# A change to a kernel

A Trainium2 kernel in raw Bass. Each change is traced through the code before it is run; then its result is given, and at the end why.

## The inputs

From the reference program:

~~~python
kernel_name = 'mk_conv_preact_d4_conv_nchw128_r2_8325ff'
~~~

The reference program's inputs, by name, type and shape:

~~~text
x: float32 [4, 64, 48, 48]
L0_conv_dw_w: float32 [64, 1, 3, 3]
L0_conv_dw_b: float32 [64]
L0_conv_ln_g: float32 [64]
L0_conv_ln_b: float32 [64]
L0_conv_w_off: float32 [64, 72]
L0_conv_b_off: float32 [72]
L0_conv_w_mask: float32 [64, 36]
L0_conv_b_mask: float32 [36]
L0_conv_w_in: float32 [64, 64]
L0_conv_b_in: float32 [64]
L0_conv_w_out: float32 [64, 64]
L0_conv_b_out: float32 [64]
L0_conv_bn_g: float32 [64]
L0_conv_bn_b: float32 [64]
L0_conv_bn_mean: float32 [64]
L0_conv_bn_var: float32 [64]
L1_conv_off_w0: float32 [18, 64, 3, 3]
L1_conv_off_b0: float32 [18]
L1_conv_dw0: float32 [64, 64, 3, 3]
L1_conv_db0: float32 [64]
L1_conv_off_w1: float32 [18, 64, 3, 3]
L1_conv_off_b1: float32 [18]
L1_conv_dw1: float32 [64, 64, 3, 3]
L1_conv_db1: float32 [64]
L1_conv_wg_w1: float32 [8, 128]
L1_conv_wg_b1: float32 [8]
L1_conv_wg_w2: float32 [2, 8]
L1_conv_wg_b2: float32 [2]
L1_conv_gp_w1: float32 [32, 64]
L1_conv_gp_b1: float32 [32]
L1_conv_gp_w2: float32 [32, 32]
L1_conv_gp_b2: float32 [32]
L1_conv_gp_w3: float32 [64, 32]
L1_conv_gp_b3: float32 [64]
L1_conv_cr_w: float32 [64, 64]
L1_conv_cr_b: float32 [64]
L2_conv_w1: float32 [32, 64]
L2_conv_b1: float32 [32]
L2_conv_a1: float32 []
L2_conv_w2: float32 [32, 64]
L2_conv_b2: float32 [32]
L2_conv_a2: float32 []
L2_conv_wa: float32 [64, 64]
L2_conv_ba: float32 [64]
L2_conv_aa: float32 []
L3_conv_W1: float32 [32, 64]
L3_conv_b1: float32 [32]
L3_conv_W2: float32 [36864, 32]
L3_conv_b2: float32 [36864]
~~~

## The kernel

This version passes the check below. Parts that the changes do not touch are left out, as marked.

~~~python
import concourse.bass as bass
from concourse import mybir
from contextlib import ExitStack, contextmanager
F32 = mybir.dt.float32
U32 = mybir.dt.uint32
ALU = mybir.AluOpType
ACT = mybir.ActivationFunctionType
AX = mybir.AxisListType
NB, C, HH, WW = 4, 64, 48, 48
PIX = HH * WW
COLS = 2 * PIX
PT = 128
# ... lines 13 to 17 left out
IH, IW = 4, 6
WH, WX = IH + 6, IW + 6
KW = WH * WX
TAPS = 9
G = 4
ROWS = 8
CH = ROWS * WW
CPI = HH // ROWS
# ... lines 26 to 30 left out
S1 = 2 * TAPS
# ... lines 32 to 36 left out
        self.eng, self.sem, self.off, self.n = eng, sem, 0, 0
# ... lines 38 to 43 left out
        before, self.off, self.n = self.n, self.n + i * per, 0
# ... lines 45 to 47 left out
def signal(k, name):
    k["signals"].append(k["nc"].alloc_semaphore(name))
# ... lines 50 to 60 left out
    loads = []
# ... lines 62 to 78 left out
        for lo in (0, PW - 3):
# ... lines 80 to 94 left out
        def _(sp):
            for h in range(2):
                for b2 in range(2):
                    sp.dma_start(t_x[64 * h:64 * h + 64, PIX * b2:PIX * b2 + PIX],
                                 d["x"][2 * h + b2].rearrange("c y x -> c (y x)")).then_inc(x_loaded, 16)
            sp.dma_start(k["pairm"][:, :], d["pairm"]).then_inc(x_loaded, 16)
            sp.wait_ge(x_loaded, 16 * 5)
        @block.gpsimd
        def _(pool):
            for name in ("wom", "win", "wout", "crT", "waT", "offw", "l2w", "xp"):
                ins = pool.memset(k[name + "_flat"], 0.0)
            pool.memset(k["arena"][:, 0:3 * PW * C // 4], 0.0)
            pool.memset(k["eps"][:, :], 1e-5)
            pool.memset(k["ones"][:, :], 1.0).then_inc(cleared, 1)
            pool.wait_ge(cleared, 1)
# ... lines 110 to 116 left out
        def _(act):
            act.activation(k["bn"][:, 0:1], k["vec"][:, VC["bn_var"]:VC["bn_var"] + 1], ACT.Sqrt,
                           bias=k["eps"][:, 0:1]).then_inc(rooted, 1)
# ... lines 120 to 134 left out
def group_norm(nc, k, tag, padded, loads=()):
    ctx = k["ctx"]
    x, xn, xp, st = k["x"], k["xn"], k["xp"], k["stats"]
    ps = k["psum"]
# ... lines 139 to 146 left out
    loaded = signal(k, tag + "_loaded")
# ... lines 148 to 162 left out
        def _(pe):
            pe.wait_ge(sums, 1)
            pe.matmul(ps[:, 0:2], k["pairm"][:, :], st[:, 0:2], start=True, stop=True).then_inc(mean_ps, 1)
            pe.wait_ge(squares, 2)
            pe.matmul(ps[:, 512:514], k["pairm"][:, :], st[:, 6:8], start=True, stop=True).then_inc(var_ps, 1)
# ... lines 168 to 182 left out
            def _(sp):
                for dst, src in loads:
                    sp.dma_start(dst, src).then_inc(loaded, 16)
                sp.wait_ge(loaded, 16 * len(loads))
# ... lines 187 to 190 left out
    ctx, ps, xp, xn = k["ctx"], k["psum"], k["xp"], k["xn"]
    big = k["work0"]
    conv, cent, sq, root, inv, z, gel, xs = (big[:, CH * i:CH * i + CH] for i in range(8))
    xq = k["xproj"]
    S = {n: signal(k, "off0_" + n) for n in
         ("conv_ps", "conv", "mean_ps", "cent", "sq", "var_ps", "root", "z", "gelu", "om_ps", "om",
          "proj_ps", "proj", "steps", "cleared")}
# ... lines 198 to 277 left out
        def _(pool):
            pool.memset(xq.rearrange("p b y x -> p (b y x)"), 0.0).then_inc(S["cleared"], 1)
def window_counts(nc, k, om):
    ctx, ps, st = k["ctx"], k["psum"], k["small"]
    S = {n: signal(k, "wide_" + n) for n in ("top", "turned", "steps", "flag")}
    with nc.Block() as block:
        @block.vector
        def _(v):
            step = Chain(v, S["steps"])
            v.tensor_reduce(st[:, 0:1], om[:, :, 0:2 * MG], AX.XY, ALU.max, apply_absolute_value=True)\
                .then_inc(S["top"], 1)
            v.wait_ge(S["turned"], 1)
            step(v.tensor_reduce(st[0:1, 1:2], ps[0:1, 0:128], AX.X, ALU.max))
            v.tensor_scalar(k["flag"][:, :], st[0:1, 1:2], 1.0, None, ALU.is_gt).then_inc(S["flag"], 1)
        @block.tensor
        def _(pe):
            pe.wait_ge(S["top"], 1)
            pe.transpose(ps[0:1, 0:128], st[:, 0:1], k["ident"][:, :]).then_inc(S["turned"], 1)
W = 5
def window_weights(nc, k, om, hp, hn, A, parts, rest, tmp):
    ctx = k["ctx"]
    S = {n: signal(k, "ww_" + n) for n in
         ("shifted", "exped", "steps", "hats", "ready", "prod", "used", "a", "part", "cleared")}
# ... lines 301 to 307 left out
    hats = [hn3, off, hp3]
# ... lines 309 to 315 left out
    POOLED = (1, 4, 7)
    with nc.Block() as block:
# ... lines 318 to 339 left out
        def _(v):
# ... lines 341 to 356 left out
            for n in range(9):
# ... lines 358 to 367 left out
                add = v.tensor_tensor(dst, dst, src.rearrange("p n x y -> p n y x"), ALU.add)
# ... lines 369 to 382 left out
    ps, xq, x = k["psum"], k["xproj"], k["x"]
    BF = mybir.dt.bfloat16
    S = {n: signal(k, "wt_" + n) for n in
         ("turned", "at", "spread", "prod", "sum1", "sum2", "acc", "gated", "gate", "added")}
# ... lines 387 to 391 left out
    p_y = ps[:, 2560:2560 + CH]
    prod = [[pr[:, (W * u + v) * CH:(W * u + v + 1) * CH] for v in range(W)] for u in range(W)]
    yb = [tail[:, CH * i:CH * i + CH] for i in range(2)]
    def walk(eng, chunk):
        chunk(0, 0, 0, True, False)
        with eng.Fori(0, CPI - 1) as i:
            chunk(0, i + 1, i + 1, False, False)
        with eng.Fori(0, CPI - 1) as i:
            chunk(1, i, i + CPI, False, False)
        chunk(1, CPI - 1, 2 * CPI - 1, False, True)
# ... lines 402 to 415 left out
            def keep(n, u):
                act.wait_ge(S["turned"], n * W + (u + 1))
                act.activation(att[0:R, CH * u:CH * u + CH], p_t[u % 2], ACT.Copy).then_inc(S["at"], 1)
# ... lines 419 to 465 left out
            pe.sem_inc(S["at"], 1)
# ... lines 467 to 494 left out
def pixels_out(nc, k, tag, window, buf, loads=()):
    ps = k["psum"]
    TP, NTP = 2 * PW, ROWS // 2
    xs = [buf[:, ROWS * PW * i:ROWS * PW * i + ROWS * PW] for i in range(2)]
    at = 2 * ROWS * PW
    pp = [buf[0:TP, at + NTP * 128 * i:at + NTP * 128 * (i + 1)] for i in range(2)]
    p_x = [ps[0:TP, 512 * i:512 * i + NTP * 128] for i in range(2)]
    S = {n: signal(k, tag + "_" + n) for n in ("xs", "turned", "pp", "stored0", "stored1", "loaded", "xs0")}
# ... lines 503 to 532 left out
        def _(act):
            for b2, r, n, par in turns(act):
                act.wait_ge(S["turned"], n + 2)
                act.wait_ge(S[f"stored{par}"], (n + (1 - par)) * 16)
                act.activation(pp[par], p_x[par], ACT.Copy).then_inc(S["pp"], 1)
# ... lines 538 to 554 left out
def quads(nc, k, tag, groups):
    ctx = k["ctx"]
    A = k["arena"]
    n = C // groups
    rows = [A[0:2 * TR, 3200 * i:3200 * i + 3200].rearrange("p (x c) -> p x c", c=C) for i in range(2)]
    T = A[0:2 * TR, 6400:6400 + TR * 4 * C]
    T6 = T.rearrange("p (x g q n) -> p x g q n", g=groups, q=4, n=n)
    cleared = signal(k, tag + "_cleared")
    loaded = signal(k, tag + "_loaded")
    spread = signal(k, tag + "_spread")
# ... lines 565 to 573 left out
        def _(pool):
            pool.memset(A[0:2 * TR, 0:6400], 0.0).then_inc(cleared, 1)
            for bb in range(2):
                pool.wait_ge(loaded, NL * (bb + 1))
                if bb:
                    pool.wait_ge(stored, 16 * bb)
                copy(pool, pool.tensor_copy, 0).then_inc(spread, 1)
        @block.scalar
        def _(act):
            for bb in range(2):
                act.wait_ge(loaded, NL * (bb + 1))
                if bb:
                    act.wait_ge(stored, 16 * bb)
                copy(act, lambda o, i: act.activation(o, i, ACT.Copy), 1).then_inc(spread, 1)
        @block.vector
        def _(v):
            for bb in range(2):
                v.wait_ge(loaded, NL * (bb + 1))
                if bb:
                    v.wait_ge(stored, 16 * bb)
                for q in (2, 3):
                    copy(v, v.tensor_copy, q).then_inc(spread, 1)
# ... lines 596 to 662 left out
            def _(act):
                act.wait_ge(shifted, 1)
                fl = mask[:, 0:M, :].rearrange("p t n -> p (t n)")
                act.activation(fl, fl, ACT.Exp).then_inc(exped, 1)
def sample(nc, k, tag, idx, frac, mask, ns, xfirst, row, first):
    ctx, ps = k["ctx"], k["psum"]
    A = k["arena"]
    gat = [A[:, ns * row * i:ns * row * (i + 1)].rearrange("p (s n) -> p s n", s=ns) for i in range(2)]
    at = 2 * ns * row
    w4 = A[:, at:at + 2 * ns * 4].rearrange("p (h s q) -> p h s q", h=2, q=4)
    at += 8 * ns
    S = {n: signal(k, f"{tag}_{n}") for n in
         ("idx0", "idx1", "got0", "got1", "turn", "summed0", "summed1", "turned", "turned_sb",
          "taken", "prod", "act", "add", "steps", "steps_act")}
# ... lines 677 to 685 left out
    def tile(i, h):
        return bass.ds(i * 2 + h, 1)
    with nc.Block() as block:
# ... lines 689 to 701 left out
        def _(v):
# ... lines 703 to 707 left out
            with v.Fori(0, NT) as i, step.body(i, per, NT):
# ... lines 709 to 738 left out
                if first:
                    v.wait_ge(S["act"], i + 1)
                    xs = k["x"][:, bass.ds(i * PT, PT)]
                    v.tensor_tensor(yb[:, 0:128], yb[:, 0:128], yb[:, 128:256], ALU.mult).then_inc(S["prod"], 1)
                    v.wait_ge(S["prod"], i + 1)
                    v.tensor_tensor(xs, xs, yb[:, 0:128], ALU.add).then_inc(S["add"], 1)
# ... lines 745 to 757 left out
                act.sem_inc(S["add"], 1)
# ... lines 759 to 767 left out
        else:
            sc = k["sc"]
# ... lines 770 to 795 left out
NO1 = 2 * S1
R3 = 3 * NO1
K3 = R3 + 1
def offsets1(nc, k, raw, o3, w):
    ps, xp = k["psum"], k["xp"]
    NP = CPI // 2
    y = [[w[0:R3, CH * (2 * h + c):CH * (2 * h + c) + CH] for c in range(2)] for h in range(2)]
    hi = [[w[0:R3, CH * 4 + CH // 2 * (2 * h + c):CH * 4 + CH // 2 * (2 * h + c + 1)].bitcast(mybir.dt.bfloat16)
           for c in range(2)] for h in range(2)]
    S = {n: signal(k, "off1_" + n) for n in ("conv_ps", "raw", "rep_ps", "y", "hi", "dropped", "o3", "ones")}
    p_c = [[ps[:, 512 * (2 * par + h):512 * (2 * par + h) + CH] for h in range(2)] for par in range(2)]
    p_y = [[ps[0:R3, 512 * (4 + 2 * h + c):512 * (4 + 2 * h + c) + CH] for c in range(2)] for h in range(2)]
# ... lines 808 to 810 left out
    with nc.Block() as block:
# ... lines 812 to 820 left out
                    pool.tensor_copy(o3[0:R3, cols], y[h][c]).then_inc(S["o3"], 1)
        @block.tensor
        def _(pe):
            def conv(b2, i, n):
# ... lines 825 to 833 left out
            def spread(b2, i, n):
                pe.wait_ge(S["raw"], 2 * (n + 1))
                if n:
                    pe.wait_ge(S["y"], 4 * n)
                for h, c in four:
                    mm = pe.matmul(p_y[h][c], k["rep1"][64 * c:64 * c + 64, :], raws[64 * c:64 * c + 64, h, b2, i, :],
                                   start=True, stop=True)
                mm.then_inc(S["rep_ps"], 1)
# ... lines 842 to 847 left out
        def _(act):
            def keep(b2, i, n):
                act.wait_ge(S["conv_ps"], n + 1)
                for h in range(2):
                    act.activation(raws[:, h, b2, i, :], p_c[n % 2][h], ACT.Identity, bias=k["offb"][:, 0:1])\
                        .then_inc(S["raw"], 1)
            for b2, i, n in pairs:
                if n == 0:
                    keep(b2, i, n)
                for q in range(2):
                    for e, (h, c) in enumerate(four):
# ... lines 859 to 862 left out
                        act.activation(hi[h][c], y[h][c], ACT.Copy).then_inc(S["hi"], 1)
# ... lines 864 to 866 left out
        def _(v):
            for b2, i, n in pairs:
                v.wait_ge(S["rep_ps"], n + 1)
                for e, (h, c) in enumerate(four):
                    if n:
                        v.wait_ge(S["o3"], 4 * (n - 1) + e + 1)
                    v.tensor_tensor(y[h][c], p_y[h][c], k["rel1"][0:R3, :], ALU.add).then_inc(S["y"], 1)
                for q in range(2):
                    for e, (h, c) in enumerate(four):
                        v.wait_ge(S["hi"], 8 * n + 4 * q + e + 1)
# ... lines 877 to 879 left out
    ps, st, n = k["psum"], k["small"], 128
    S = {n_: signal(k, "wide1_" + n_) for n_ in ("top", "turned", "steps", "flag")}
    with nc.Block() as block:
        @block.vector
        def _(v):
            step = Chain(v, S["steps"])
            v.tensor_reduce(st[0:n, 0:1], raw, AX.X, ALU.max, apply_absolute_value=True).then_inc(S["top"], 1)
            v.wait_ge(S["turned"], 1)
            step(v.tensor_reduce(st[0:1, 1:2], ps[0:1, 0:n], AX.X, ALU.max))
            v.tensor_scalar(k["flag"][:, :], st[0:1, 1:2], 2.0, None, ALU.is_gt).then_inc(S["flag"], 1)
        @block.tensor
        def _(pe):
            pe.wait_ge(S["top"], 1)
            pe.transpose(ps[0:1, 0:n], st[0:n, 0:1], k["ident"][0:n, 0:n]).then_inc(S["turned"], 1)
def turn_offsets1(nc, k, raw, om, w):
    ps, d = k["psum"], k["dram"]
    NO = 2 * NO1
    NP = CPI // 2
    xs = w[:, 0:2 * CH].rearrange("p (h n) -> p h n", h=2)
    raws = raw.rearrange("p (h b m) -> p h b m", h=2, b=2)
    S = {n: signal(k, "to1_" + n) for n in ("xs", "turned", "om", "cleared", "loaded")}
# ... lines 901 to 904 left out
    with nc.Block() as block:
        @block.scalar
        def _(act):
            act.sem_inc(S["turned"], 2)
            for b2, i, n in turns(act):
                act.wait_ge(S["turned"], n * 2)
                act.activation(xs, raws[:, :, b2, bass.ds(i * CH, CH)], ACT.Copy).then_inc(S["xs"], 1)
        @block.tensor
        def _(pe):
            pe.sem_inc(S["om"], 1)
            for n in range(1, 2 * NP + 1):
                pe.wait_ge(S["xs"], n)
                for c in range(2):
                    pe.wait_ge(S["om"], (n - 1) * 2 + (c + 1))
                    own = slice(64 * c, 64 * c + NO1)
# ... lines 920 to 925 left out
        def _(v):
            for b2, i, n in turns(v):
                for c in range(2):
                    v.wait_ge(S["turned"], (n - 1) * 2 + (c + 3))
                    v.tensor_copy(om[:, bass.ds((i * 2 + (b2 * CPI + c)) * (2 * TPC), 2 * TPC), :]
                                  .rearrange("p t n -> p (t n)"), ps[:, 0:TPC * NO]).then_inc(S["om"], 1)
        @block.gpsimd
        def _(pool):
            pool.memset(k["dws2_flat"], 0.0).then_inc(S["cleared"], 1)
        @block.sync
        def _(sp):
            sp.wait_ge(S["cleared"], 1)
            for m in range(TAPS):
                for u in range(2):
                    s = 2 * m + u
                    v, tap = s // TAPS, s % TAPS
# ... lines 942 to 1092 stand in the diff
    return sc.rearrange("p h n -> p (h n)")[:, chunk_cols(n)]
def fuse1(nc, k):
    ctx, ps = k["ctx"], k["psum"]
    sc, xn, x, st = k["sc"], k["xn"], k["x"], k["small"]
    S = {n: signal(k, "fuse_" + n) for n in
         ("v", "pe", "act", "steps", "mix_ps", "mixed", "gated", "added", "gsteps")}
# ... lines 1099 to 1111 left out
    with nc.Block() as block:
        @block.vector
        def _(v):
# ... lines 1115 to 1119 left out
            v.tensor_scalar(pool4, pool4, 1.0 / PIX, None, ALU.mult).then_inc(S["v"], 1)
# ... lines 1121 to 1128 left out
            v.tensor_copy(wide[:, :].rearrange("b (v c) -> b v c", v=2),
                          wts.unsqueeze(2).to_broadcast([4, 2, C])).then_inc(S["v"], 1)
            v.wait_ge(S["pe"], 3)
            step(v.tensor_copy(st[:, 32:36], ps[:, 2560:2564]))
            for b in range(NB):
                h = b // 2
                last = v.tensor_scalar(mixw[:, b, 64 * h:64 * h + 64], k["stack2"][:, :], st[:, 32 + b:33 + b],
                                       None, ALU.mult)
            last.then_inc(S["v"], 1)
            v.wait_ge(S["act"], 5)
            v.sem_inc(S["added"], 2)
            for b2, r, n, par in turns(v):
                v.wait_ge(S["mix_ps"], n)
                xs = x[:, bass.ds(r * CH + b2 * PIX, CH)]
                v.tensor_tensor(xs, xs, p_mix[par], ALU.add).then_inc(S["added"], 1)
                v.wait_ge(S["added"], n + 2)
                v.wait_ge(S["gated"], n)
                v.tensor_tensor(xs, xs, gx[par], ALU.add).then_inc(S["mixed"], 1)
        @block.tensor
        def _(pe):
# ... lines 1149 to 1164 left out
            pe.sem_inc(S["mixed"], 2)
# ... lines 1166 to 1205 left out
def project2(nc, k, work, at, q4, k4, qp, kp, ones, loaded):
    ps, xn, al, neg = k["psum"], k["xn"], k["alphas"], k["neg"]
    S = {n: signal(k, "proj2_" + n) for n in
         ("e_ps", "e_split", "e_out", "v_ps", "v_biased", "v_split", "v_out", "ones", "steps")}
# ... lines 1210 to 1218 left out
    with nc.Block() as block:
        @block.gpsimd
        def _(pool):
            pool.memset(ones, 1.0).then_inc(S["ones"], 1)
            pool.wait_ge(S["ones"], 1)
            for h in range(2):
                pool.memset(kp[64 * h + HID:64 * h + HID + 1, :], 1.0).then_inc(S["ones"], 1)
                pool.wait_ge(S["ones"], 2 + h)
            pool.memset(k["xp_flat"], 0.0).then_inc(S["ones"], 1)
            pool.wait_ge(S["ones"], 4)
# ... lines 1229 to 1263 left out
        def _(v):
# ... lines 1265 to 1272 left out
            def biased(n, par):
                v.wait_ge(S["v_ps"], n + 1)
                if n >= 2:
                    v.wait_ge(S["v_split"], n - 1)
                v.tensor_tensor(ya[par].rearrange("p (t c) -> p t c", c=C), p_v[par].rearrange("p (t c) -> p t c", c=C),
                                k["ba"][:, :].unsqueeze(1).to_broadcast([128, 2 * TPC, C]), ALU.add)\
                    .then_inc(S["v_biased"], 1)
# ... lines 1280 to 1287 left out
        def _(sp):
            sp.wait_ge(S["e_out"], 2 * CPI)
            for u in range(NB):
                b2, h = divmod(u, 2)
                for src, dst in ((k4, kp), (q4, qp)):
                    sp.dma_start(dst[64 * h:64 * h + HID, PIX * b2:PIX * b2 + PIX], src[HID * u:HID * u + HID, :])\
                        .then_inc(loaded, 16)
def attend2(nc, k, at, q4, k4, qp, kp, ones, loaded, work):
    ps, x = k["psum"], k["x"]
    W2 = 2 * CH
    SLOTS = 6
# ... lines 1299 to 1301 left out
    both = work[:, o + 2 * W2:o + 3 * W2]
# ... lines 1303 to 1305 left out
    part, mx, mrow = work[:, o:o + 72], work[:, o + 72:o + 84], work[0:12, o + 84:o + 212]
    S = {n: signal(k, "att_" + n) for n in
         ("scores", "probs", "values", "pairs", "reduced", "maxima", "turned", "row", "row_set", "pool_added",
          "sums", "sums_out", "both_out", "steps", "added")}
# ... lines 1310 to 1312 left out
    NJ = TPI
# ... lines 1314 to 1323 left out
        at = 1024 if m >= LEAD else 2048 * (m % 2)
# ... lines 1325 to 1334 left out
    with nc.Block() as block:
        @block.sync
        def _(sp):
            for ib in range(CPI):
                sp.wait_ge(S["row"], ib + 1)
                for u in range(NB):
                    b2, h = divmod(u, 2)
                    sp.dma_start(qp[64 * h + HID:64 * h + HID + 1, PIX * b2 + CH * ib:PIX * b2 + CH * ib + CH],
                                 mrow[3 * u:3 * u + 3, :]).then_inc(S["row_set"], 16)
# ... lines 1344 to 1449 left out
            def keep(blk):
                act.wait_ge(S["values"], NJ * (blk + 1))
                if blk:
                    act.wait_ge(S["added"], blk)
                act.activation(both.rearrange("p (h n) -> p h n", h=2), p_o, ACT.Copy).then_inc(S["both_out"], 1)
# ... lines 1455 to 1469 left out
        def _(pool):
            for blk in range(BLOCKS):
                acc = acc_pool[blk % 2]
                for q in range(1, NJ):
                    g = NJ * blk + q
                    pool.wait_ge(S["probs"], g + 1)
                    if q == 1:
                        if blk >= 2:
                            pool.wait_ge(S["sums"], blk - 1)
                        first = pt[NJ * blk % SLOTS]
                    else:
                        pool.wait_ge(S["pool_added"], blk * P_ADDS + q - 1)
                        first = acc
                    pool.tensor_tensor(acc, first, pt[g % SLOTS], ALU.add).then_inc(S["pool_added"], 1)
        @block.vector
        def _(v):
# ... lines 1486 to 1505 left out
                v.tensor_copy(mrow, p_turn).then_inc(S["row"], 1)
# ... lines 1507 to 1515 left out
            def add_x(blk):
                ib, b2 = divmod(blk, 2)
                v.wait_ge(S["steps"], 3 * blk + 3)
                xs = x[:, PIX * b2 + CH * ib:PIX * b2 + CH * ib + CH]
# ... lines 1520 to 1540 left out
def dynamic3(nc, k):
    ps, x, xp, d = k["psum"], k["x"], k["xp"], k["dram"]
    A = k["arena"]
# ... lines 1544 to 1546 left out
    at = n_w + TAPS * C
    gen = A[:, at:at + n_w]
# ... lines 1549 to 1555 left out
    S = {n: signal(k, "dyn_" + n) for n in
         ("steps", "pooled", "h_ps", "hbd", "gen_ps", "gen_act", "gen_v", "moved0", "moved1", "wb",
          "conv_ps", "added", "stored")}
# ... lines 1559 to 1567 left out
    with nc.Block() as block:
# ... lines 1569 to 1610 left out
        def _(act):
            for g in range(0, N_G, 2):
                act.wait_ge(S["gen_ps"], g + 1)
                act.activation(g3[:, g, :], p_g[g % 4], ACT.Copy).then_inc(S["gen_act"], 1)
        @block.vector
        def _(v):
# ... lines 1617 to 1619 left out
            v.tensor_tensor(gm, gm, k["stats"][:, 10:12], ALU.mult).then_inc(S["pooled"], 1)
# ... lines 1621 to 1624 left out
            for q in range(4):
                r = slice(32 * q, 32 * q + 32)
                v.tensor_copy(hbd[r, 32 * q:32 * q + NB], hb[r, :]).then_inc(S["hbd"], 1)
# ... lines 1628 to 1634 left out
            for b2, i, n in pairs:
                v.wait_ge(S["conv_ps"], n + 1)
                for h, c in four:
                    xs = x[64 * h:64 * h + 64, chunk(b2, i, c)]
                    v.tensor_tensor(xs, xs, p_c[n % 2][h][64 * c:64 * c + 64, :], ALU.add).then_inc(S["added"], 1)
def clear_borders(nc, k):
    cleared = signal(k, "borders_cleared")
    with nc.Block() as block:
        @block.gpsimd
        def _(pool):
            pool.memset(k["xp_flat"], 0.0).then_inc(cleared, 1)
            pool.wait_ge(cleared, 1)
# ... lines 1647 to 1650 left out
        def _(sp):
            for h in range(2):
                sp.dma_start(k["dram"]["out"][2 * h:2 * h + 2].rearrange("b c y x -> c b (y x)"),
                             k["x"][64 * h:64 * h + 64, :].rearrange("c (b n) -> c b n", b=2)).then_inc(stored, 16)
            sp.wait_ge(stored, 32)
STAGES = 4
WIDE = 1
def program(nc, dram):
    with ExitStack() as ctx:
        k = {"ctx": ctx, "dram": dram, "nc": nc, "signals": []}
        def sb(name, shape, dt=F32):
            k[name] = ctx.enter_context(nc.sbuf_tensor(name + "_sb", shape, dt))
            return k[name]
        sb("x", [128, COLS])
        sb("xn", [128, COLS])
# ... lines 1666 to 1672 stand in the diff
                            ("wom", [128, 2 * OM]), ("win", [128, 128]), ("wout", [128, 128]),
                            ("crT", [128, 128]), ("waT", [128, 128]), ("w31T", [128, 128]),
                            ("offw", [128, TAPS, 64]), ("l2w", [128, 128]), ("drop", [R3, 2]),
                            ("eps", [128, 1]), ("ones", [128, 1]), ("dwdiag", [128, TAPS, 128]), ("bn", [128, 6]),
                            ("stats", [128, 12]), ("small", [128, 40]), ("wide", [4, 128]),
# ... lines 1678 to 1689 left out
        AR = 33000
        arena = sb("arena", [128, AR])[:, :]
# ... lines 1692 to 1694 left out
        k["xw"] = nc.dram_tensor("pixel_major", (NB, PW, PW, C), F32).ap()
        k["tab"] = nc.dram_tensor("quads", (NB * TR, TR * 4 * C), F32).ap()
        loads = load_stage(nc, k)
# ... lines 1698 to 1707 left out
        with nc.If(wide < WIDE):
# ... lines 1709 to 1712 left out
            A = arena[:, at:at + M * G * W * W]
            assert at + M * G * W * W <= xq0
            BF = mybir.dt.bfloat16
# ... lines 1716 to 1741 left out
        BF = mybir.dt.bfloat16
        om1 = arena[:, 0:M * NO1].rearrange("p (t n) -> p t n", n=NO1)
        size = S1 * CH
        work1 = arena[:, M * NO1:M * NO1 + 6 * CH]
        at = M * NO1 + 6 * CH
# ... lines 1747 to 1749 left out
        bmat = [arena[0:KW, 0:size]]
        o3 = arena[0:K3, size:size + 2 * PIX].bitcast(BF)
        at = size + 2 * PIX
        def window_slot(at):
            return arena[0:KW, at:at + 2 * (WW // IW) * C].rearrange("p (u t c) -> p u t c", u=2, c=C)
        win = [window_slot(at)]
# ... lines 1756 to 1761 left out
        k["dws2_flat"] = arena[:, at:at + TAPS * 128]
        k["dws2"] = k["dws2_flat"].rearrange("p (t o) -> p t o", o=128)
        out1 = arena[:, at:at + 2 * (ROWS * PW + ROWS // 2 * 128)]
        low1 = at + TAPS * 128
        bmat.append(arena[0:KW, at:at + size])
# ... lines 1767 to 1775 stand in the diff
                   .rearrange("p (y x) -> p y x", y=ROWS), out1, loads)
        offsets1(nc, k, raw, o3, work1)
        widest1(nc, k, raw)
# ... lines 1779 to 1785 stand in the diff
            frac1 = arena[:, at:AR].rearrange("p (t n) -> p t n", n=NO1)
            at -= (M + 2) * S1
            idx1 = arena[:, at:at + (M + 2) * S1].bitcast(U32).rearrange("p (t n) -> p t n", n=S1)
            assert low1 <= at
            yield_places(nc, k, "pl1", om1, idx1, frac1, None, S1, False, at, AR)
# ... lines 1791 to 1799 left out
        at = arena[:, 3 * COLS:low].rearrange("p (t c) -> p t c", c=2 * C)
        ones = arena[:, low:low + C]
        work = arena[:, low + C:AR]
        loaded = signal(k, "halves_loaded")
# ... lines 1804 to 1810 left out
def yield_places(nc, k, tag, om, idx, frac, mask, ns, xfirst, low, AR):
    M = 2 * NT
    base = k[f"base_{tag}"] = k["ctx"].enter_context(nc.sbuf_tensor("base_" + tag, [128, TPI, 2 * ns], F32))
    goff = k["ctx"].enter_context(nc.sbuf_tensor("goff_" + tag, [128, NB, ns], F32))
    loaded = signal(k, tag + "_consts")
    with nc.Block() as block:
        @block.sync
        def _(sp):
            sp.dma_start(base[:, :, :], k["dram"]["base_" + tag]).then_inc(loaded, 16)
            sp.dma_start(goff[:, :, :], k["dram"]["goff_" + tag].partition_broadcast(128)).then_inc(loaded, 16)
            sp.wait_ge(loaded, 32)
    A = k["arena"]
    n = M * 2 * ns
    at = M * om.shape[2]
# ... lines 1825 to 1827 left out
def kernel(**inputs):
# ... lines 1829 to 1832 left out
    I = {n: np.asarray(a) for n, a in inputs.items()}
# ... lines 1834 to 1836 left out
    L1 = {n[8:]: v for n, v in I.items() if n.startswith("L1_conv_")}
# ... lines 1838 to 1843 left out
    rows = np.arange(3 * 2 * G * 5)
    a["sel"] = ((rows % 5)[:, None, None] == np.arange(5)[None, :, None]) & \
        (((rows // 5) % (2 * G))[:, None, None] == (np.arange(128) // 16)[None, None, :])
    a["sel"] = a["sel"].astype(ml_dtypes.bfloat16)
    a["pairm"] = np.kron(np.eye(64), np.full((2, 2), 1.0 / (2 * PIX))).astype(f)
    a["halfm"] = np.kron(np.eye(2), np.full((64, 64), 1.0 / 64)).astype(f)
    a["stack2"] = np.concatenate([np.eye(64, dtype=f)] * 2, 0)
    a["b_om"] = np.concatenate([L0["b_off"], L0["b_mask"]])
# ... lines 1852 to 1858 stand in the diff
    a["wgb2"] = L1["wg_b2"]
    a["gp1T"] = np.concatenate([L1["gp_w1"].T] * 2, 0)
    a["gpb1"] = L1["gp_b1"][:, None]
    a["gp2T"] = L1["gp_w2"].T
    a["gpb2"] = L1["gp_b2"][:, None]
# ... lines 1864 to 1874 left out
    a["dws"] = np.stack([L1["dw0"], L1["dw1"]]).reshape(2, C, C, TAPS).transpose(0, 3, 2, 1)
    row = np.arange(R3) % NO1
    tap, axis = row // 2 % TAPS, row % 2
    y, xx = np.divmod(np.arange(CH), WW)
    a["rel1"] = np.where(axis[:, None] == 0, y % IH + tap[:, None] // 3 + 2,
# ... lines 1880 to 1888 stand in the diff
    a["b2"] = L3["b2"].reshape(C, C, TAPS).transpose(1, 2, 0).reshape(C, -1)
    pix = np.arange(PIX).reshape(TPI, PT).T
    y, xx = pix // WW, pix % WW
    tap = np.arange(TAPS)
    b0 = np.stack([xx[..., None] + tap // 3, y[..., None] + tap % 3], -1)
# ... lines 1894 to 1900 left out
    arrays, dram = {}, {}
    for n, v in a.items():
        arrays["in_" + n] = np.ascontiguousarray(v)
        dram[n] = nc.dram_tensor("in_" + n, arrays["in_" + n].shape,
                                 mybir.dt.from_np(arrays["in_" + n].dtype), kind="ExternalInput").ap()
    dram["out"] = nc.dram_tensor("out_x", (NB, C, HH, WW), F32, kind="ExternalOutput").ap()
# ... lines 1907 to 1909 left out
~~~

## The check

Each version is built for the chip and then run in the instruction-level simulator with its race detector on. The run must end, and the outputs must be finite and agree with the reference within bounds. A version can fail by a data race, a semaphore race, a deadlock, NaN or inf, wrong values, a read of memory that it has not written, or a refusal by the build. The simulator fills memory that was never written with NaN and refuses most reads of bytes that still belong to an earlier tile.

## Change 1, to the kernel above

~~~diff
--- before.py
+++ after.py
@@ -942,151 +942,204 @@
                     sp.dma_start(k["dws2"][64 * u:64 * u + 64, m, 64 * v:64 * v + 64], d["dws"][v, tap])\
                         .then_inc(S["loaded"], 16)
             sp.wait_ge(S["loaded"], 16 * S1)
-def windows1(nc, k, o3, bmat, win, sc, smp, tmp):
+def sample_slots():
+    groups = [(0, 1), (0, 2), (1, 2), (0, 3), (0, 1), (0, 2), (1, 3), (1, 2), (2, 3)]
+    places, rows = {}, {g: [] for g in range(4)}
+    for axis, per, size in ((0, 3, IH + 6), (1, 2, IW + 6)):
+        held = {g: [] for g in range(4)}
+        for t, ys in enumerate(groups):
+            own = ys if axis == 0 else [g for g in range(4) if g not in ys]
+            for e, g in enumerate(own):
+                held[g].append(2 * t + e)
+        for g in range(4):
+            for at in range(0, len(held[g]), per):
+                slot = len(rows[g])
+                rows[g].append((axis, held[g][at:at + per]))
+                for q, s in enumerate(held[g][at:at + per]):
+                    places[axis, s] = (g, slot, q + 3 * axis)
+    assert all(len(r) <= 4 for r in rows.values())
+    return places, rows
+def windows1(nc, k, o3, bmat, win, sc, smp, hats, xs):
     ps = k["psum"]
     S = {n: signal(k, "win_" + n) for n in
-         ("loaded0", "loaded1", "spread", "abs", "hat_x", "z", "b", "pe_turn", "pool_turn", "clamped_v", "sampled", "kept", "conv", "sc")}
+         ("loaded0", "loaded1", "places", "absed", "hats", "spread", "x_out", "weights", "sampled", "kept", "conv", "sc")}
     NQ = NB * CPI
     NTX = WW // IW
     PAIRS = 2 * (NTX // 2)
-    p_d = [ps[0:KW, 1024 * i:1024 * i + 1024].rearrange("p (a n) -> p a n", a=2)[:, :, 0:CH] for i in range(2)]
-    mag = [tmp[0:KW, 2 * CH * i:2 * CH * i + 2 * CH].rearrange("p (a n) -> p a n", a=2) for i in range(2)]
-    pq = [ps[:, 512 * (4 + i):512 * (4 + i) + TAPS * IH * 2 * IW] for i in range(2)]
-    pc = [ps[64 * v:64 * v + 64, 512 * (6 + v):512 * (6 + v) + CH] for v in range(2)]
+    STEPS = S1 // 2
+    places, _ = sample_slots()
+    p_y = [ps[0:KW, 1024 * i:1024 * i + 1024].rearrange("p (e n) -> p e n", e=2)[:, :, 0:CH] for i in range(2)]
+    p_x = ps[0:KW, 2048:3072].rearrange("p (e n) -> p e n", e=2)[:, :, 0:CH]
+    p_place = [ps[:, at:at + 1024].rearrange("p (e n) -> p e n", e=2)[:, :, 0:CH] for at in (3072, 2048)]
+    pq = [ps[:, 512 * (6 + i):512 * (6 + i) + TAPS * IH * 2 * IW] for i in range(2)]
+    pc = [ps[:, 512 * (2 + v):512 * (2 + v) + CH // 2] for v in range(2)]
     S4 = smp.rearrange("p (s y x) -> p s y x", s=TAPS, y=ROWS)
-    def walk(eng, gen, mul):
-        gen(eng, 0, 0, None)
-        with eng.Fori(0, NQ // 2 - 1) as i:
-            for par in range(2):
-                gen(eng, i * 2 + (par + 1), 1 - par, lambda part, n=i * 2 + par, p=par: mul(eng, n, p, part))
-        gen(eng, NQ - 1, 1, lambda part: mul(eng, NQ - 2, 0, part))
-        for part in range(S1):
-            mul(eng, NQ - 1, 1, part)
-    FIRST = 1
-    POOLED = [(0, 3), (3, 6), (6, 9), (9, 12), (12, 14), (14, 16), (16, 17)]
-    assert FIRST + PAIRS + TAPS == S1
+    hat = hats.rearrange("p (q n) -> p q n", q=4)
     with nc.Block() as block:
         @block.sync
         def _(sp):
             phased = k["xw"].rearrange("b y (j t) c -> b (y j) t c", j=IW)
-            for b in range(NB):
-                with sp.Fori(0, CPI // 2) as i:
-                    for par in range(2):
-                        sp.wait_ge(S["sampled"], (i * 2 + (par + b * CPI + 1)) * PAIRS)
-                        for band in range(2):
-                            for a in range(2):
-                                src = phased[b, bass.ds(i * (2 * ROWS * IW) + (par * ROWS + band * IH) * IW, WH * IW),
-                                             a:a + WW // IW, :]
-                                sp.dma_start(win[par][KW // 2 * a:KW // 2 * (a + 1), band, :, :], src)\
-                                    .then_inc(S[f"loaded{par}"], 16)
+            for n in range(NQ):
+                b, r = divmod(n, CPI)
+                if n >= 2:
+                    sp.wait_ge(S["sampled"], (n - 1) * PAIRS)
+                for band in range(2):
+                    for a in range(2):
+                        first = (ROWS * r + band * IH) * IW
+                        sp.dma_start(win[n % 2][KW // 2 * a:KW // 2 * (a + 1), band, :, :],
+                                     phased[b, first:first + WH * IW, a:a + WW // IW, :]).then_inc(S[f"loaded{n % 2}"], 16)
         @block.tensor
         def _(pe):
-            def gen(pe, n, par, mul):
-                for s in range(S1):
-                    c = n * S1 + (s + 1)
-                    pe.wait_ge(S["abs"], c)
-                    for a in range(2):
-                        mm = pe.matmul(p_d[s % 2][:, a, :], k["sel1"][:, 2 * s + a, :], o3[:, chunk_cols(n)],
+            def place(m, half):
+                if half == 0:
+                    if m >= 2:
+                        pe.wait_ge(S["kept"], (m - 1) * PAIRS)
+                elif m:
+                    pe.wait_ge(S["x_out"], m * STEPS)
+                for e in range(2):
+                    mm = pe.matmul(p_place[half][:, e, :], k["selp"][:, 2 * half + e, :], o3[:, CH * m:CH * m + CH],
+                                   start=True, stop=True)
+                mm.then_inc(S["places"], 1)
+            def spread(m, t):
+                g = m * STEPS + t
+                if t == 0:
+                    pe.wait_ge(S["hats"], 2 * (m + 1))
+                else:
+                    pe.wait_ge(S["x_out"], g)
+                if t < 2 and m:
+                    pe.wait_ge(S["weights"], m * STEPS)
+                elif t >= 2:
+                    pe.wait_ge(S["weights"], g - 1)
+                if t == 1 and m >= 2:
+                    pe.wait_ge(S["sc"], m - 1)
+                for axis in range(2):
+                    for e in range(2):
+                        row, slot, q = places[axis, 2 * t + e]
+                        out = p_x[:, e, :] if axis else p_y[t % 2][:, e, :]
+                        mm = pe.matmul(out, k["spr"][32 * row:32 * row + 32, q, :], hat[32 * row:32 * row + 32, slot, :],
                                        start=True, stop=True)
-                    mm.then_inc(S["spread"], 1)
-                    if mul is not None:
-                        mul(s)
-            def mul(pe, n, par, part):
-                part -= FIRST
-                if part == 0:
-                    pe.wait_ge(S["b"], (n + 1) * len(POOLED))
-                    pe.wait_ge(S["clamped_v"], n + 1)
-                    pe.wait_ge(S[f"loaded{par}"], (n - par) * 32 + 64)
-                if 0 <= part < PAIRS:
-                    band, pair = divmod(part, NTX // 2)
-                    pe.wait_ge(S["kept"], n * PAIRS + (part + 1))
-                    out = pq[part % 2].rearrange("p (s y x) -> p s y x", s=TAPS, y=IH)
-                    for t in range(2):
-                        tile = 2 * pair + t
-                        for v in range(2):
-                            rhs = bmat[par].rearrange("p (s y x) -> p s y x", s=S1, y=ROWS)[
-                                :, TAPS * v:TAPS * v + TAPS, IH * band:IH * band + IH, IW * tile:IW * tile + IW]
-                            mm = pe.matmul(out[64 * v:64 * v + 64, :, :, IW * t:IW * t + IW],
-                                           win[par][0:KW, band, tile, :], rhs, start=True, stop=True,
-                                           skip_group_check=True)
-                    mm.then_inc(S["sampled"], 1)
-                elif part >= PAIRS:
-                    if part == PAIRS:
-                        pe.wait_ge(S["kept"], n * PAIRS + (PAIRS + 2))
-                        pe.wait_ge(S["sc"], n + 1)
-                        pe.sem_inc(S["pe_turn"], 1)
-                    t = part - PAIRS
+                mm.then_inc(S["spread"], 1)
+            def sample(n, i):
+                if i == 0:
+                    pe.wait_ge(S["weights"], (n + 1) * STEPS)
+                    pe.wait_ge(S[f"loaded{n % 2}"], 64 * (n // 2 + 1))
+                    if n + 1 < NQ:
+                        pe.wait_ge(S["absed"], 2 * (n + 2))
+                if n * PAIRS + i >= 2:
+                    pe.wait_ge(S["kept"], n * PAIRS + i - 1)
+                band, pair = divmod(i, NTX // 2)
+                out = pq[i % 2].rearrange("p (s y x) -> p s y x", s=TAPS, y=IH)
+                weights = bmat[n % 2].rearrange("p (s y x) -> p s y x", s=S1, y=ROWS)
+                for t in range(2):
+                    tile = 2 * pair + t
                     for v in range(2):
-                        mm = pe.matmul(pc[v], k["dws"][64 * v:64 * v + 64, t, :],
-                                       smp[64 * v:64 * v + 64, CH * t:CH * t + CH],
-                                       start=(t == 0), stop=(t == TAPS - 1))
-                    if t == TAPS - 1:
-                        mm.then_inc(S["conv"], 1)
-            pe.sem_inc(S["abs"], 2)
-            pe.sem_inc(S["kept"], 2)
-            pe.sem_inc(S["sc"], 1)
-            pe.sem_inc(S["sampled"], 2 * PAIRS)
-            walk(pe, gen, mul)
+                        mm = pe.matmul(out[64 * v:64 * v + 64, :, :, IW * t:IW * t + IW], win[n % 2][0:KW, band, tile, :],
+                                       weights[:, TAPS * v:TAPS * v + TAPS, IH * band:IH * band + IH,
+                                               IW * tile:IW * tile + IW], start=True, stop=True, skip_group_check=True)
+                mm.then_inc(S["sampled"], 1)
+            def conv(n, taps):
+                if taps[0] == 0:
+                    pe.wait_ge(S["kept"], (n + 1) * PAIRS)
+                    pe.wait_ge(S["weights"], (n + 1) * STEPS + (STEPS - 1 if n + 1 < NQ else 0))
+                for t in taps:
+                    for v in range(2):
+                        own = slice(64 * v, 64 * v + 64)
+                        for h in range(2):
+                            at = CH * t + CH // 2 * h
+                            mm = pe.matmul(pc[v][64 * h:64 * h + 64, :], k["dws"][own, t, :], smp[own, at:at + CH // 2],
+                                           start=(t == 0), stop=(t == TAPS - 1), skip_group_check=True)
+                if taps[-1] == TAPS - 1:
+                    mm.then_inc(S["conv"], 1)
+            place(0, 0)
+            place(0, 1)
+            for t in range(STEPS):
+                spread(0, t)
+            place(1, 0)
+            place(1, 1)
+            for n in range(NQ):
+                for t in range(STEPS):
+                    if n + 1 < NQ:
+                        spread(n + 1, t)
+                    if t < PAIRS:
+                        sample(n, t)
+                if n + 2 < NQ:
+                    place(n + 2, 0)
+                    conv(n, range(0, 3))
+                    place(n + 2, 1)
+                    conv(n, range(3, TAPS))
+                else:
+                    conv(n, range(TAPS))
         @block.scalar
         def _(act):
-            def gen(act, n, par, mul):
-                for s in range(S1):
-                    c = n * S1 + (s + 1)
-                    act.wait_ge(S["z"], c)
-                    act.wait_ge(S["spread"], c)
-                    act.activation(mag[s % 2], p_d[s % 2], ACT.Abs).then_inc(S["abs"], 1)
-                    if mul is not None:
-                        mul(s)
-            def mul(act, n, par, part):
-                part -= FIRST
-                if 0 <= part < PAIRS:
-                    band, pair = divmod(part, NTX // 2)
-                    act.wait_ge(S["sampled"], n * PAIRS + (part + 1 + 2 * PAIRS))
-                    if part == 0:
-                        act.wait_ge(S["conv"], n + 1)
-                    act.activation(S4[:, :, IH * band:IH * band + IH, 2 * IW * pair:2 * IW * pair + 2 * IW],
-                                   pq[part % 2].rearrange("p (s y x) -> p s y x", s=TAPS, y=IH), ACT.Copy)\
-                        .then_inc(S["kept"], 1)
-            act.sem_inc(S["z"], 2)
-            act.sem_inc(S["conv"], 1)
-            walk(act, gen, mul)
+            def magnitude(m, half):
+                act.wait_ge(S["places"], 2 * m + half + 1)
+                act.activation(hat[:, 2 * half:2 * half + 2, :], p_place[half], ACT.Abs).then_inc(S["absed"], 1)
+            def keep_x(m, t):
+                g = m * STEPS + t
+                act.wait_ge(S["spread"], g + 1)
+                if g >= 2:
+                    act.wait_ge(S["weights"], g - 1)
+                act.activation(xs[t % 2].rearrange("p (e n) -> p e n", e=2), p_x, ACT.Copy).then_inc(S["x_out"], 1)
+            def keep(n, i):
+                band, pair = divmod(i, NTX // 2)
+                act.wait_ge(S["sampled"], n * PAIRS + i + 1)
+                if i == 0 and n:
+                    act.wait_ge(S["conv"], n)
+                act.activation(S4[:, :, IH * band:IH * band + IH, 2 * IW * pair:2 * IW * pair + 2 * IW],
+                               pq[i % 2].rearrange("p (s y x) -> p s y x", s=TAPS, y=IH), ACT.Copy)\
+                    .then_inc(S["kept"], 1)
+            magnitude(0, 0)
+            magnitude(0, 1)
+            for t in range(STEPS):
+                keep_x(0, t)
+            magnitude(1, 0)
+            magnitude(1, 1)
+            for n in range(NQ):
+                for t in range(STEPS):
+                    if n + 1 < NQ:
+                        keep_x(n + 1, t)
+                    if t < PAIRS:
+                        keep(n, t)
+                if n + 2 < NQ:
+                    magnitude(n + 2, 0)
+                    magnitude(n + 2, 1)
         @block.vector
         def _(v_):
-            def gen(v_, n, par, mul):
-                for s in range(S1):
-                    c = n * S1 + (s + 1)
-                    v_.wait_ge(S["abs"], c + 2)
-                    v_.tensor_scalar(mag[s % 2][:, 1, :], mag[s % 2][:, 1, :], 1.0, 1.0, ALU.min, ALU.subtract)\
-                        .then_inc(S["hat_x"], 1)
-                    v_.wait_ge(S["hat_x"], c)
-                    if s == 0:
-                        v_.wait_ge(S["sampled"], (n + 1) * PAIRS)
-                    v_.scalar_tensor_tensor(bmat[par][:, CH * s:CH * s + CH], mag[s % 2][:, 0, :], 1.0,
-                                            mag[s % 2][:, 1, :],
-                                            ALU.subtract, ALU.mult).then_inc(S["z"], 1)
-                    if s == S1 - 1:
-                        v_.wait_ge(S["z"], c + 2)
-                        own = bmat[par][:, CH * s:CH * s + CH]
-                        v_.tensor_scalar(own, own, 0.0, None, ALU.max).then_inc(S["clamped_v"], 1)
-                    if mul is not None:
-                        mul(s)
-            def mul(v_, n, par, part):
-                if part == S1 - 1:
-                    v_.wait_ge(S["conv"], n + 2)
-                    for v in range(2):
-                        last = v_.tensor_scalar(sc_cols(sc, n)[64 * v:64 * v + 64, :], pc[v],
-                                                k["dbs"][64 * v:64 * v + 64, 0:1], None, ALU.add)
-                    last.then_inc(S["sc"], 1)
-            walk(v_, gen, mul)
-        @block.gpsimd
-        def _(pool):
-            def gen(pool, n, par, mul):
-                for lo, hi in POOLED:
-                    pool.wait_ge(S["z"], n * S1 + (hi + 2))
-                    pool.sem_inc(S["pool_turn"], 1)
-                    part = bmat[par][:, CH * lo:CH * hi]
-                    pool.tensor_scalar(part, part, 1.0, 0.0, ALU.min, ALU.max).then_inc(S["b"], 1)
-            walk(pool, gen, lambda *a: None)
+            def hats_of(m, half):
+                v_.wait_ge(S["absed"], 2 * m + half + 1)
+                own = hat[:, 2 * half:2 * half + 2, :]
+                v_.tensor_scalar(own, own, 1.0, 1.0, ALU.min, ALU.subtract).then_inc(S["hats"], 1)
+            def weight(m, t):
+                g = m * STEPS + t
+                v_.wait_ge(S["x_out"], g + 1)
+                if t == 0 and m >= 2:
+                    v_.wait_ge(S["sampled"], (m - 1) * PAIRS)
+                v_.tensor_tensor(bmat[m % 2][:, 2 * CH * t:2 * CH * t + 2 * CH].rearrange("p (e n) -> p e n", e=2),
+                                 p_y[t % 2], xs[t % 2].rearrange("p (e n) -> p e n", e=2), ALU.mult)\
+                    .then_inc(S["weights"], 1)
+            def biased(n):
+                v_.wait_ge(S["conv"], n + 1)
+                for v in range(2):
+                    for h in range(2):
+                        at = CH * n + CH // 2 * h
+                        last = v_.tensor_scalar(sc.rearrange("p h n -> p (h n)")[64 * v:64 * v + 64, at:at + CH // 2],
+                                                pc[v][64 * h:64 * h + 64, :], k["dbs"][64 * h:64 * h + 64, v + 1:v + 2], None,
+                                                ALU.add)
+                last.then_inc(S["sc"], 1)
+            hats_of(0, 0)
+            hats_of(0, 1)
+            for t in range(STEPS):
+                weight(0, t)
+            hats_of(1, 0)
+            hats_of(1, 1)
+            for n in range(NQ):
+                if n + 1 < NQ:
+                    for t in range(STEPS):
+                        weight(n + 1, t)
+                if n + 2 < NQ:
+                    hats_of(n + 2, 0)
+                    hats_of(n + 2, 1)
+                biased(n)
 def chunk_cols(n):
     return bass.ds(n * CH, CH)
 def sc_cols(sc, n):
@@ -1666,7 +1719,7 @@
         sb("xp", [128, 2, PH, PH])
         for name, shape in [("vec", [128, len(V64)]), ("dw", [128, TAPS]), ("ident", [128, 128]),
                             ("pairm", [128, 128]), ("halfm", [128, 128]), ("b_om", [128, OM]),
-                            ("b1_3", [128, 1]), ("ba", [128, C]), ("offb", [128, 1]), ("dbs", [128, 1]),
+                            ("b1_3", [128, 1]), ("ba", [128, C]), ("offb", [128, 1]), ("dbs", [128, 3]),
                             ("wg1T", [128, 8]), ("wgb1", [8, 1]), ("wg2T", [8, 2]), ("wgb2", [4, 2]),
                             ("gp1T", [128, 32]), ("gpb1", [32, 1]), ("gp2T", [32, 32]), ("gpb2", [32, 1]),
                             ("gp3T", [32, 128]), ("l2b", [128, 2]), ("stack2", [128, 64]), ("alphas", [128, 3]), ("neg", [128, 5]),
@@ -1767,9 +1820,13 @@
         at += size
         win.append(window_slot(at))
         at += 2 * (WW // IW) * C
-        k["sel1"] = arena[0:K3, at:at + NO1 * KW // 2].bitcast(BF).rearrange("p (s n) -> p s n", s=NO1)
-        assert at + NO1 * KW // 2 <= AR
-        loads = [(k["rel1"], dram["rel1"]), (k["rep1"], dram["rep1"]), (k["sel1"], dram["sel1"])] + \
+        k["selp"] = arena[0:K3, at:at + 2 * 128].bitcast(BF).rearrange("p (q n) -> p q n", q=4)
+        at += 2 * 128
+        k["spr"] = arena[:, at:at + 5 * KW].rearrange("p (q n) -> p q n", q=5)
+        at += 5 * KW
+        xs1 = [arena[0:KW, at + 2 * CH * i:at + 2 * CH * i + 2 * CH] for i in range(2)]
+        assert at + 4 * CH <= AR
+        loads = [(k["rel1"], dram["rel1"]), (k["rep1"], dram["rep1"]), (k["selp"], dram["selp"]), (k["spr"], dram["spr"])] + \
             [(k["dws"][64 * v:64 * v + 64, :, :], dram["dws"][v].rearrange("t c o -> c t o")) for v in range(2)]
         xn = k["xn"]
         pixels_out(nc, k, "pix1", lambda b2, r: xn[:, bass.ds(r * CH + b2 * PIX, CH)]
@@ -1779,7 +1836,7 @@
         wide = nc.values_load(k["flag"][0:1, 0:1], min_val=0, max_val=1)
         with nc.If(wide < WIDE):
             smp = k["xp_flat"][:, 0:TAPS * CH]
-            windows1(nc, k, o3, bmat, win, k["sc"], smp, k["xp_flat"][:, TAPS * CH:TAPS * CH + 4 * CH])
+            windows1(nc, k, o3, bmat, win, k["sc"], smp, k["xp_flat"][:, TAPS * CH:TAPS * CH + 4 * CH], xs1)
         with nc.Else():
             turn_offsets1(nc, k, raw, om1, work1)
             at = AR - M * NO1
@@ -1852,7 +1909,8 @@
     a["b1_3"] = np.tile(L3["b1"], 4)[:, None]
     a["ba"] = L2["ba"]
     a["offb"] = np.tile(np.pad(np.concatenate([L1["off_b0"], L1["off_b1"]]), (0, 64 - NO1)), 2)[:, None]
-    a["dbs"] = np.concatenate([L1["db0"], L1["db1"]])[:, None]
+    db = np.stack([L1["db0"], L1["db1"]], 1)
+    a["dbs"] = np.concatenate([db.T.reshape(128, 1), np.tile(db, (2, 1))], 1)
     a["wg1T"] = L1["wg_w1"].T
     a["wgb1"] = L1["wg_b1"][:, None]
     a["wg2T"] = L1["wg_w2"].T
@@ -1880,9 +1938,22 @@
                          xx % IW + tap[:, None] % 3 + 2).astype(f)
     a["drop"] = np.stack([np.arange(R3) >= NO1, np.arange(R3) >= 2 * NO1], 1).astype(f) * f(-1)
     half, i, j = (v.ravel() for v in np.meshgrid(range(2), range(WH), range(IW), indexing="ij"))
-    own = -np.stack([i, IW * half + j])[np.arange(NO1) % 2][None]
-    spread = np.repeat((row[:, None] == np.arange(NO1))[:, :, None], KW, 2)
-    a["sel1"] = np.concatenate([spread, own]).astype(ml_dtypes.bfloat16)
+    _, slots = sample_slots()
+    selp, spr = np.zeros((K3, 4, 128), f), np.zeros((4, 32, 5, KW), f)
+    for g, held in slots.items():
+        for slot, (axis, samples) in enumerate(held):
+            size = WX if axis else WH
+            for q, s in enumerate(samples):
+                for e in range(size):
+                    at = 32 * g + size * q + e
+                    selp[0:R3, slot, at] = row == 2 * s + axis
+                    selp[R3, slot, at] = -e
+    for q in range(3):
+        spr[:, WH * q:WH * q + WH, q] = np.arange(WH)[:, None] == i
+    for q in range(2):
+        spr[:, WX * q:WX * q + WX, 3 + q] = np.arange(WX)[:, None] == IW * half + j
+    a["selp"] = selp.astype(ml_dtypes.bfloat16)
+    a["spr"] = spr.reshape(128, 5, KW)
     a["rep1"] = (np.arange(128)[:, None] % 64 == row).astype(f)
     a["W2"] = L3["W2"].reshape(C, C, TAPS, HID).transpose(3, 1, 2, 0).reshape(HID, 4, -1).transpose(1, 0, 2)\
         .reshape(128, -1)
~~~

### Trace

1. The diff, hunk by hunk.
 - `sample_slots()`: new host helper that places 18 samples × 2 axes in four 32-partition groups.
 - `windows1`: rewritten. `Fori` walks become Python loops and the gpsimd part is dropped. PSUM views: `p_y` banks 0-1 / 2-3, `p_x` banks 4-5, `p_place` banks 6-7 and 4-5, `pq` banks 6 and 7, `pc[v]` bank 2+v. New buffers are `hat`, `xs`; new semaphores `places, absed, hats, spread, x_out, weights`.
 - `dbs` becomes [128, 3].
 - `sel1` is replaced by `selp`, `spr` and `xs1` in the arena, and the loads change.
 - The call passes `xs1`. The host builds `dbs`, `selp`, `spr`.

2. Constants. CH = 8·48 = 384, NQ = 4·6 = 24, PAIRS = 2·4 = 8, STEPS = 9, KW = 10·12 = 120, K3 = 109. Each `e` slice is 384 fp32 inside one 512-column bank. `pq` uses 9·4·12 = 432 columns and `pc` 192. Every matmul output stays in one bank.

3. Host packing. Each `ys` holds two groups and the x axis takes the other two, so at step t the four matmuls of `spread` read four distinct row groups. Do two row tiles meet in one bank? They write banks 0/1 (or 2/3), 4 and 5, one each, so no. Axis 0 fits 3·10 = 30 rows and axis 1 fits 2·12 = 24, both ≤ 32. Unused columns of `selp` are zero, so `hat` there is min(0,1)-1 = -1: finite and multiplied by zero in `spr`. The product (min(|y|,1)-1)(min(|x|,1)-1) equals the old clamped weight.

4. `hat` reuse. `magnitude(m,half)` waits `places` 2m+half+1. `place(m,·)` is issued after all of `spread(m-1,·)`, and the PSUM page of the Trainium skill states that matmuls start and complete in program order. The old reads of `hat` are therefore finished. `hats_of` waits `absed`, and `spread(m,0)` waits `hats` 2(m+1). Closed.

5. Banks 4-5. `place(m,1)` waits `x_out` 9m, so the last `keep_x` of m-1 has read them. `spread(m,0)` waits `hats`, hence `absed`; later steps wait `x_out` g. Closed.

6. Banks 6-7. `place(n+2,0)` waits `kept` 8(n+1), all of n evacuated. `sample(n,0)` waits `absed` 2(n+2), so the magnitudes of n+1 are out. For n = 0 that is 4, both halves of m = 0 and m = 1. Each later sample waits `kept` 8n+i-1, two back. Closed.

7. `xs` parity. t restarts at 0 after t = 8, so `xs[0]` is used twice in a row. `keep_x(m,0)` itself waits only `weights` g-1. Does `weight(m-1,8)` still read it? `keep_x(m,0)` also waits `spread` g+1, and `spread(m,0)` waited `weights` 9m, which includes that read. The same wait covers `p_y[0]`. For t = 2, g-1 = 9m+1 covers step 0.

8. `bmat` and `win`. `weight(m,0)` waits `sampled` 8(m-1), so sample m-2 is done. The load for n waits the same count, and `sample` waits `loaded` 64(n//2+1) on one semaphore per slot, with the next increments gated by `sampled`. Closed.

9. `smp`. `keep(n,0)` waits `conv` n, and `conv(n,·)` waits `kept` 8(n+1). Closed. Within `pc`, the two row tiles go to separate banks (v) and the halves h to separate quadrants, so their accumulation groups do not clear each other's bits.

10. Banks 2-3, shared by `p_y[1]` and `pc`. Against `p_y[1]`: `conv(n)` waits `weights` 9(n+1)+8, which covers `weight(n+1,7)`, the last odd step. In the other direction `spread(m,1)` has `if t == 1 and m >= 2: pe.wait_ge(S["sc"], m - 1)`, so `biased(m-2)` has read `pc` first.

11. `pc` against its own next write. `pc` has a single copy, indexed by v only. The removed code waited `pe.wait_ge(S["sc"], n + 1)` before every convolution; now `sc` is waited only in `spread`. Question: what orders `conv(n)` after `biased(n-1)`? For n = 1, `spread(2,1)` in iteration 1 waits `sc` 1, which covers `biased(0)`. For n = 12, `spread(13,1)` waits `sc` 12, covering `biased(11)`. For n = 22, `spread(23,1)` waits `sc` 22, covering `biased(21)`.

12. The last trip, n = 23. `if n + 1 < NQ` is false, so no `spread(24,1)` exists, and the last `sc` wait stays at 22. Needed is 23, the increment of `biased(22)`. The tensor engine's remaining waits are: `sample(23,·)` on `weights` 216, `loaded1` and `kept`; `conv(23)` on `kept` 192 and `weights` 216.
 `weights` 216 comes from `weight(23,8)`, which the vector queue issues before `biased(22)`, so it carries nothing about it. `kept` comes from the scalar engine, whose waits are `sampled`, `conv` 23, `spread`, `weights`, `places`; `conv` 23 says only that the convolution finished. No chain carries `sc` 23 back.

13. Consequence. `biased(22)` reads `pc` in banks 2 and 3 with four `tensor_scalar` instructions after `conv` 23. `conv(23)`, whose t = 0 matmul has `start=True`, writes the same columns in both partition halves. The eight samples in between usually take longer, but that is timing and not an order. The PSUM page also warns that a TensorE write and a VectorE access on one bank and quadrant collide unless a semaphore separates them.

14. Remaining points. `biased` takes one PSUM input and a pointer scalar on matching partitions 64h, legal for VectorE. `dbs` columns 1 and 2 hold `db` tiled twice, matching `v + 1`; its load line is left out. The arena grows by 256+600+1536-2160 = 232 columns per partition, under an assertion. For progress, `spread(n+2,1)` waits `sc` n+1, and `biased(n)` needs `conv(n)`, issued earlier, so no cycle appears.

15. Weighing. Values, counts and progress hold on the traced trips. The one unclosed pair is the read of `pc` by `biased(22)` against its overwrite by `conv(23)`: the wait on `sc` went with the old block and its replacement sits in `spread`, absent on the last trip. An ordering-based detector is expected to report it on any schedule, so the forecast is a data race in PSUM.

Verdict before the run: it fails with a data race (chance of passing: 9 in 100).

### Result

The version failed with a data race.

~~~text
PsumBankConflict: PSUM bank conflict (core 0): PE WRITE(ps) and the earlier DVE READ(ps) both use PSUM bank 2, partitions 0-31, and nothing orders them: the earlier instruction is DVE instruction #891 and engine PE is only synchronized with DVE instructions through #890.
Prior Instruction I-9890 : DVE TensorScalarPtr wait:S[win_conv]>=23 out=[dt.float32@arena_sb_set+21568:[[33000, 64], [1, 192]]] in=[dt.float32@ps_set+1024:[[4096, 64], [1, 192]], dt.float32@dbs_sb_set+1:[[3, 64], [1, 1]]] op0=AluOpType.add reverse0=False op1=AluOpType.bypass reverse1=False apply_transpose=False is_tensor_scalar_addr=False is_scalar_tensor_tensor=False is_tensor_tensor_scan=False negate_second_output=False 
Current Instruction I-8040 :  PE Matmult wait:S[win_weights]>=216 out=[dt.float32@ps_set+1024:[[4096, 64], [1, 192]]] in=[dt.float32@xp_sb_set:[[5000, 64], [1, 192]], dt.float32@arena_sb_set+12544:[[33000, 64], [1, 64]]] start_tensor_calc=True stop_tensor_calc=False tile_size=(64, 64) tile_position=(0, 0) 
Prior Instruction Traceback:
  File 
~~~

## Trying a fix

Step 12 found this fault. The message's DVE instruction #891, waiting `win_conv` >= 23, is in `biased(22)`. The PE matmul, waiting `win_weights` >= 216, starts `conv(23)` in bank 2. PE is synchronized only through #890, so `conv` itself must wait on `sc`.

~~~diff
--- before.py
+++ after.py
@@ -1042,4 +1042,6 @@
                     pe.wait_ge(S["kept"], (n + 1) * PAIRS)
                     pe.wait_ge(S["weights"], (n + 1) * STEPS + (STEPS - 1 if n + 1 < NQ else 0))
+                    if n:
+                        pe.wait_ge(S["sc"], n)
                 for t in taps:
                     for v in range(2):
~~~

`conv(23)` now waits `sc` 23, the increment on the last read in `biased(22)`, so banks 2 and 3 are both covered. For n = 1 to 22 the count repeats the wait of `spread(n + 1, 1)`. No cycle appears: `biased(22)` needs only `conv` 23 and earlier vector work, all issued before. Buffers and arithmetic stay as they are. The remaining risk is a later fault that the first one hid, in the values or in left-out lines. Chance of passing: 88 in 100.

The patched version passed the check.

The run confirms that `conv(23)` needed `sc` 23 and that no second fault was hidden in the simulator; the patched version was not run on a chip. The patch cures the fault with a real order. It binds only at n = 23, since `spread(n + 1, 1)` already waits the same count before. It gives up the freedom of `conv(23)` to overlap `biased(22)`.

## Why change 1 failed

The rule that decides the case, from the message and the Trainium skill's PSUM page: a TensorE write and a VectorE read of one bank and quadrant need a semaphore between them. Before the change `pe.wait_ge(S["sc"], n + 1)`, with one increment given in advance by `pe.sem_inc(S["sc"], 1)`, ordered each convolution after the previous chunk's read. By that page an overlap on a chip would raise `PSUM_COLLISION` and corrupt reads; eight samples lie between, so overlap there is possible rather than certain (not run).

The trace in hindsight. The forecast was right, by the real cause. Steps 12 and 13 decided it, and they hold. Step 1 is wrong in two details that do not bear on the verdict: it lists `spread` among the new semaphores, but the removed list already had that name; and it calls `hat` a new buffer, but `hat` is a new view of the slice that the old code took as `tmp`. Recounted: `weights` 9·24 = 216, `kept` 8·24 = 192, arena growth 256 + 600 + 1536 - 2160 = 232 columns. The pass of the patched version agrees with steps 3 to 10 in the simulator. Step 14 rested on a left-out line for the load of `dbs`, and said so.

To carry over. When a software-pipelined loop moves a buffer's release wait into the next item's producer, check each trip on which that producer is skipped, here the last, for every buffer that the wait protected.
